# Two-layer gated scan with cell, ternary feed-forward, multi-level and windowed attention

A Trainium2 kernel in raw Bass, and a series of changes to it. Each change is traced through the code, then its result is given.

The sequence is cut into 32 chunks of 32 tokens, and the blocks of PE, ScalarE and VectorE walk 38 turns of 32 steps, so that scan, cell, projection, attention and tail work on different chunks in the same turn. In a scan step PE adds the recurrent product to one of the two PSUM banks `Z[0]` and `Z[1]`, ScalarE takes a tanh of the step's columns, and VectorE forms the new state; the semaphores `z`, `th` and `h` carry the chain, one increment each per step. While one bank is scanned, `bias_tensor` and `scan_input` fill columns 0 to 255 of the other for the next turn. `keep_warm` adds products of zeros to columns 256 to 511 of that other bank. The remaining stages share the banks `PB`, `FR`, `RG` and `OB` and are ordered by counted semaphores.

## The inputs

The reference program's inputs, by name, type and shape:

~~~text
L0_attn_a_x: float32 [4, 1024, 128]
L0_attn_a_gamma: float32 [128]
L0_attn_a_gWi: float32 [128, 128]
L0_attn_a_gWif: float32 [128, 128]
L0_attn_a_gWhf: float32 [128, 128]
L0_attn_a_gbhf: float32 [128]
L0_attn_a_lWi: float32 [2, 128, 128]
L0_attn_a_lWif: float32 [2, 128, 128]
L0_attn_a_lWhf: float32 [2, 128, 128]
L0_attn_a_lbhf: float32 [2, 128]
L0_attn_a_l_init_hidden: float32 [2, 128]
L0_attn_b_Wq: float32 [128, 128]
L0_attn_b_Wk: float32 [128, 128]
L0_attn_b_Wv: float32 [128, 128]
L0_attn_b_Wkl: float32 [128, 128]
L0_attn_b_Wvl: float32 [128, 128]
L0_attn_b_haar_Wk: float32 [4, 8, 8]
L0_attn_b_haar_Wv: float32 [4, 8, 8]
L0_attn_b_haar_scale: float32 [4]
L0_attn_b_Wg: float32 [128, 256]
L0_attn_b_bg: float32 [128]
L0_attn_b_Wgo: float32 [1, 128]
L0_attn_b_bgo: float32 [1]
L0_attn_b_Wo: float32 [128, 128]
L0_attn_b_bo: float32 [128]
L0_ffn_weight: float32 [128, 128]
~~~

## The kernel

This version passes the check below. Parts that the changes do not touch are left out, as marked.

~~~python
from contextlib import ExitStack
import concourse.bass as bass
from concourse import mybir
ALU = mybir.AluOpType
ACT = mybir.ActivationFunctionType
AX = mybir.AxisListType
F32 = mybir.dt.float32
BATCH, TOKENS, D = 4, 1024, 128
TC = 32
CHUNKS = TOKENS // TC
HEADS, DH = 16, 8
E9 = DH + 1
HG = 4
LEVELS = 5
LAG = 2
SCAN_TURNS = CHUNKS + LAG
FRONT = 3
PROJ = 4
ATTN = 5
TAIL = 6
TURNS = CHUNKS + TAIL
SV = BATCH * E9
VW = HEADS * SV
HALF = VW // 2
QW = HEADS * TC
OW = BATCH * HG * E9
NEG = -1.0e30
LN_EPS = 1.0e-5
ROUND = 1.5 * 2.0 ** 23
NORM_FLOOR = 1.0e-24 / D
MATS = ["i1", "f1", "r1", "i2", "f2", "r2", "gi", "gf", "gh", "wk", "wv", "qT", "klT", "vlT", "kT", "vT",
        "g1T", "g2T", "oT", "tern", "go"] + [f"hk{l}" for l in range(4)] + [f"hv{l}" for l in range(4)]
CONSTS = {"ident": 128, "means": LEVELS * 128, "causal": TC, "hmask": HEADS, "bmask": BATCH, "gmask": HG,
          "addmask": 3 * TC, "neghalf": 2, "ones": 128}
def build(nc, ins, out):
    with ExitStack() as ctx:
        def sb(name, shape):
            return ctx.enter_context(nc.sbuf_tensor(name, shape, F32))
        def ps(name, shape=(128, 512)):
            return ctx.enter_context(nc.psum_tensor(name, list(shape), F32))
        sems = {}
        def S(name):
            if name not in sems:
                sems[name] = ctx.enter_context(nc.semaphore(name))
            return sems[name]
        W = sb("W", [128, len(MATS) * 128])
        w = {n: W[:, 128 * k:128 * k + 128] for k, n in enumerate(MATS)}
        C = sb("C", [128, sum(CONSTS.values())])
        c_, at = {}, 0
        for n, k in CONSTS.items():
            c_[n] = C[:, at:at + k]
            at += k
        COLS = sb("COLS", [128, 12])
        ROWS = sb("ROWS", [2, 5 * 128 + 256])
        G1 = sb("G1", [128, 128])
        X = sb("X", [128, CHUNKS, 128])
        xn = sb("xn", [128, 128])
        XNT = sb("XNT", [128, CHUNKS, 128])
        GX = [sb(f"GX{p}", [128, 128]) for p in range(2)]
        HH = [sb(f"HH{p}", [128, TC + 1, 8, 2]) for p in range(2)]
        EF = [sb(f"EF{p}", [128, 8, 2]) for p in range(2)]
        TH = [sb(f"TH{p}", [128, 8, 2]) for p in range(2)]
        NH = [sb(f"NH{p}", [128, TC, 8]) for p in range(2)]
        TN = [sb(f"TN{p}", [128, TC, 8]) for p in range(2)]
        st = sb("st", [128, 6])
        sm = sb("sm", [128, 16])
        xl = sb("xl", [128, 128])
        wtmp = sb("wtmp", [128, 128])
        ws = sb("ws", [128, 18])
        hb = sb("hb", [128, 2])
        WL = sb("WL", [128, 6, BATCH * HG])
        WKL = W[:, 128 * MATS.index("hk0"):128 * MATS.index("hk0") + 512]
        WVL = W[:, 128 * MATS.index("hv0"):128 * MATS.index("hv0") + 512]
        lnb = {n: sb("ln_" + n, [128, 10]) for n in "abd"}
        VE = [sb(f"VE{p}", [128, LEVELS, HEADS, BATCH, E9]) for p in range(2)]
        VEL = [sb(f"VEL{p}", [128, HEADS, BATCH, E9]) for p in range(4)]
        KL = [sb(f"KL{p}", [128, 128]) for p in range(4)]
        KP = [sb(f"KP{p}", [128, 768]) for p in range(2)]
        KR = [sb(f"KR{p}", [128, 640]) for p in range(2)]
        QL = sb("QL", [128, BATCH, HEADS, TC])
        QG = [sb(f"QG{p}", [128, BATCH, HEADS, TC]) for p in range(2)]
        ST = sb("ST", [128, LEVELS, HEADS, BATCH, E9])
        DT = sb("DT", [128, LEVELS, HG * SV])
        qr = sb("qr", [128, 128])
        WARM_COLS = 256
        zeros = ctx.enter_context(nc.sbuf_tensor("zeros", [128, 256], mybir.dt.bfloat16))
        A = [sb(f"A{p}", [128, HEADS, TC]) for p in range(2)]
        SL, SR = sb("SL", [128, 3, HEADS, TC]), sb("SR", [128, 3, HEADS, TC])
        lmx, nmx = sb("lmx", [128, HEADS]), sb("nmx", [128, HEADS])
        RN, GO = sb("RN", [128, 96]), sb("GO", [128, 96, DH])
        GS, LT, GT, DF, h2s, xts, cd, la, laT, xb, gu, gu2, gt_, sg, ta, m2, mix, x3, ld, ldT = (
            sb(n, [128, 128]) for n in ("GS LT GT DF h2s xts cd la laT xb gu gu2 gt_ sg ta m2 mix x3 ld ldT").split())
        x4 = [sb(f"x4{p}", [128, 128]) for p in range(2)]
        ct = sb("ct", [128, 384])
        XM = sb("XM", [128, 640])
        EX = sb("EX", [128, 768])
        Z = [ps(f"Z{p}") for p in range(2)]
        PB = ps("PB")
        FR = ps("FR")
        RG = [ps(f"RG{p}") for p in range(2)]
        OB = ps("OB", (128, 2, 512))
        PN, PT, PE_ = PB[:, 0:256], PB[:, 256:384], PB[:, 384:512]
        ident, ones = c_["ident"], c_["ones"]
        zv = [Z[p][:, 0:256].rearrange("p (t l b) -> p t l b", l=2, b=4) for p in range(2)]
        pnv = PN.rearrange("p (t l b) -> p t l b", l=2, b=4)
        block = ctx.enter_context(nc.Block())
        def layers(i, j=None):
            return slice(0 if i < CHUNKS else 4, 8 if i >= LAG else 4)
        def turns(eng, body, last=None):
            for i in range(4):
                body(i, i % 2, i)
            with eng.Fori(4, CHUNKS - 3, 2) as i:
                for p in range(2):
                    body(i + p, p, 4)
            for i in range(CHUNKS - 2, TURNS):
                body(i, i % 2, i)
        def weights_vector(v):
            tern = w["tern"]
            v.wait_ge(S("mats"), 16)
            v.scalar_tensor_tensor(out=wtmp[:], in0=tern, scalar=-1.0, in1=tern, op0=ALU.mult, op1=ALU.max).then_inc(S("w1"), 1)
            v.wait_ge(S("w1"), 1)
            v.tensor_reduce(ws[:, 0:1], wtmp[:], AX.X, ALU.add).then_inc(S("w2"), 1)
            for n in ["hk0", "hk1", "hk2", "hk3", "hv0", "hv1", "hv2", "hv3"]:
                blk = w[n].rearrange("p (h e) -> p h e", e=DH)
                v.tensor_tensor(blk, blk, c_["hmask"].rearrange("p (h o) -> p h o", o=1).broadcast_to([128, HEADS, DH]),
                                ALU.mult).then_inc(S("w_blk"), 1)
            v.wait_ge(S("w_tot"), 1)
            v.tensor_scalar(ws[:, 1:2], PE_[:, 0:1], 1.0 / (D * D), LN_EPS, ALU.mult, ALU.max).then_inc(S("w3"), 1)
            v.wait_ge(S("w3"), 1)
            v.reciprocal(ws[:, 2:3], ws[:, 1:2]).then_inc(S("w4"), 1)
            v.wait_ge(S("w4"), 1)
            v.tensor_scalar(wtmp[:], tern, ws[:, 2:3], None, ALU.mult).then_inc(S("w5"), 1)
            v.wait_ge(S("w5"), 1)
            v.tensor_scalar(wtmp[:], wtmp[:], ROUND, None, ALU.add).then_inc(S("w5"), 1)
            v.wait_ge(S("w5"), 2)
# ... lines 136 to 164 left out
        def weights_tensor(pe):
            pe.wait_ge(S("w2"), 1)
            nc.tensor.matmul(PE_[:, 0:1], ones, ws[:, 0:1], start=True, stop=True).then_inc(S("w_tot"), 1)
            pe.wait_ge(S("w_blk"), 8)
            for n in range(4):
                nc.tensor.matmul(FR[:, 128 * n:128 * n + 128], w["wk"], w[f"hk{n}"], start=True, stop=True)
            for n in range(4):
                mm = nc.tensor.matmul(RG[0][:, 128 * n:128 * n + 128], w["wv"], w[f"hv{n}"], start=True, stop=True)
            mm.then_inc(S("w_lev"), 1)
        def weights_scalar(act):
            act.wait_ge(S("w6"), 2)
            nc.scalar.activation(ws[:, 8:12], ws[:, 4:8], ACT.Exp).then_inc(S("w_exp"), 1)
            act.wait_ge(S("w_lev"), 1)
            nc.scalar.copy(WKL, FR[:]).then_inc(S("w_kvl"), 1)
            nc.scalar.copy(WVL, RG[0][:]).then_inc(S("w_kvl"), 1)
        def wk_of(l):
            return w["kT"] if l == 0 else WKL[:, 128 * l - 128:128 * l]
        def wv_of(l):
            return w["vT"] if l == 0 else WVL[:, 128 * l - 128:128 * l]
        def ln_stats(v, c, tag, src, ready):
            v.wait_ge(S("v_init"), 2)
            v.wait_ge(S(ready), c + 1)
            v.bn_stats(lnb[tag][:, 0:6], src).then_inc(S(tag + "_st"), 1)
        def ln_aggregate(v, c, tag):
            v.wait_ge(S(tag + "_st"), c + 1)
            v.sem_inc(S("alone"), 1)
            v.bn_aggr(lnb[tag][:, 6:8], lnb[tag][:, 0:6]).then_inc(S(tag + "_ag"), 1)
        def ln_epsilon(v, c, tag):
            v.wait_ge(S(tag + "_ag"), c + 1)
            v.tensor_scalar(lnb[tag][:, 8:9], lnb[tag][:, 7:8], LN_EPS, None, ALU.add).then_inc(S(tag + "_ve"), 1)
        def ln_root(g, c, tag):
            g.wait_ge(S(tag + "_ve"), c + 1)
            g.tensor_tensor(lnb[tag][:, 9:10], lnb[tag][:, 8:9], c_["neghalf"][:, 0:1], ALU.pow)\
                .then_inc(S(tag + "_rs"), 1)
        def ln_apply(v, c, tag, src, dst, used):
            v.wait_ge(S(tag + "_rs"), c + 1)
            v.wait_ge(S(used), c)
            v.tensor_scalar(dst, src, lnb[tag][:, 6:7], lnb[tag][:, 9:10], ALU.subtract, ALU.mult)\
                .then_inc(S(tag + "_ln"), 1)
        def layers(i):
            return slice(0 if i < CHUNKS else 4, 8 if i >= LAG else 4)
        def scan_tensor(pe, i, p, ii, t):
            if ii or t:
                pe.wait_ge(S("h"), i * TC + t)
            else:
                pe.wait_ge(S("v_init"), 5)
            prev = HH[p][:, t, :, 1] if t else HH[1 - p][:, TC, :, 1]
            for lay in range(2):
                if layers(ii).start <= 4 * lay < layers(ii).stop:
                    for m in range(0, 128, 32):
                        mm = nc.tensor.matmul(Z[p][m:m + 32, 8 * t + 4 * lay:8 * t + 4 * lay + 4],
                                              w[f"r{lay + 1}"][:, m:m + 32], prev[:, 4 * lay:4 * lay + 4],
                                              start=False, stop=False, skip_group_check=True)
            mm.then_inc(S("z"), 1)
        def keep_warm(pe, p, n):
            for _ in range(n):
                nc.tensor.matmul(Z[1 - p][:, 256:256 + WARM_COLS], zeros[:, 0:128], zeros[:, 0:WARM_COLS], start=False,
                                 stop=False, skip_group_check=True)
        def scan_scalar(act, i, p, ii, t):
            cols = layers(ii)
            act.wait_ge(S("z"), i * TC + t + 1)
            nc.scalar.activation(TH[t % 2][:, cols, 1], Z[p][:, 8 * t + cols.start:8 * t + cols.stop],
                                 ACT.Tanh, scale=0.5).then_inc(S("th"), 1)
        def halves(v, n, hprev, nh, cols):
            v.scalar_tensor_tensor(out=EF[n % 2][:, cols, 0], in0=hprev[:, cols], scalar=-0.5, in1=nh[:, cols],
                                   op0=ALU.mult, op1=ALU.add)
            v.scalar_tensor_tensor(out=EF[n % 2][:, cols, 1], in0=hprev[:, cols], scalar=0.5, in1=nh[:, cols],
                                   op0=ALU.mult, op1=ALU.add).then_inc(S("ef"), 1)
        def scan_vector(v, i, p, ii, t):
            cols = layers(ii)
            flat = lambda a: a.rearrange("p a b -> p (a b)")
            v.wait_ge(S("th"), i * TC + t + 1)
            v.wait_ge(S("ef"), i * TC + t + 1)
            if t == 0 and ii >= LAG + 2:
                v.wait_ge(S("h2"), i - LAG - 1)
            v.tensor_tensor_scan(out=flat(HH[p][:, t + 1, cols, :]), data0=flat(TH[t % 2][:, cols, :]),
                                 data1=flat(EF[t % 2][:, cols, :]), initial=0.0, op0=ALU.mult,
                                 op1=ALU.add).then_inc(S("h"), 1)
            v.wait_ge(S("h"), i * TC + t + 1)
            if t < TC - 1:
                halves(v, t + 1, HH[p][:, t + 1, :, 1], NH[p][:, t + 1, :], cols)
            elif ii < SCAN_TURNS - 1:
                v.wait_ge(S("nh"), i + 2)
                halves(v, 0, HH[p][:, TC, :, 1], NH[1 - p][:, 0, :], layers(ii + 1))
        def norm_stats(v, c):
            v.bn_stats(st[:], X[:, c, :]).then_inc(S("n_st"), 1)
        def norm_aggregate(v, c):
            v.wait_ge(S("n_st"), c + 1)
            v.sem_inc(S("alone"), 1)
            v.bn_aggr(sm[:, 0:2], st[:]).then_inc(S("n_ag"), 1)
        def norm_epsilon(v, c):
            v.wait_ge(S("n_ag"), c + 1)
            v.tensor_scalar(sm[:, 2:3], sm[:, 1:2], LN_EPS, None, ALU.add).then_inc(S("n_ve"), 1)
        def norm_root(g, c):
            g.wait_ge(S("n_ve"), c + 1)
            g.tensor_tensor(sm[:, 3:4], sm[:, 2:3], c_["neghalf"][:, 0:1], ALU.pow).then_inc(S("n_rs"), 1)
        def norm_apply(v, c):
            v.wait_ge(S("n_rs"), c + 1)
            v.tensor_scalar(xl[:], X[:, c, :], sm[:, 0:1], sm[:, 3:4], ALU.subtract, ALU.mult).then_inc(S("n_xl"), 1)
            v.scalar_tensor_tensor(out=sm[:, 4:5], in0=sm[:, 1:2], scalar=sm[:, 3:4], in1=sm[:, 3:4],
                                   op0=ALU.mult, op1=ALU.mult).then_inc(S("n_v2"), 1)
        def norm_floor(v, c):
            v.wait_ge(S("n_v2"), c + 1)
            v.tensor_scalar(sm[:, 5:6], sm[:, 4:5], NORM_FLOOR, None, ALU.max).then_inc(S("n_mx"), 1)
        def norm_root_2(g, c):
            g.wait_ge(S("n_mx"), c + 1)
            g.tensor_tensor(sm[:, 6:7], sm[:, 5:6], c_["neghalf"][:, 0:1], ALU.pow).then_inc(S("n_rn"), 1)
# ... lines 272 to 278 left out
        def norm_residual(v, c):
            v.wait_ge(S("n_xn"), c + 1)
            v.wait_ge(S("n_r1"), c + 1)
            v.tensor_tensor(X[:, c, :], X[:, c, :], xn[:], ALU.add).then_inc(S("n_r2"), 1)
        def norm_tensor(pe, c, cc):
            pe.wait_ge(S("n_xn"), c + 1)
            if cc >= TAIL + 1:
                pe.wait_ge(S("x4"), c - TAIL)
            nc.tensor.transpose(PT, xn[:], ident).then_inc(S("n_t"), 1)
        def norm_scalar(act, c):
            act.wait_ge(S("n_t"), c + 1)
            nc.scalar.copy(XNT[:, c, :], PT).then_inc(S("n_xt"), 1)
        def bias_tensor(pe, q):
            for k in range(2):
                nc.tensor.matmul(Z[q][:, 128 * k:128 * k + 128], ROWS[0:2, 0:128], ROWS[0:2, 640 + 128 * k:768 + 128 * k],
                                 start=(k == 0), stop=False, skip_group_check=True)
        def scan_input(pe, j, jj, q, lay, cand):
            if lay == 0:
                if jj >= CHUNKS:
                    return
                pe.wait_ge(S("n_xt"), j + 1)
                rhs = XNT[:, j, :].rearrange("p (b t) -> p t b", b=BATCH)
            else:
                if jj < LAG:
                    return
                rhs = HH[q][:, 1:TC + 1, 0:4, 1]
            only = 1 if jj >= CHUNKS else 0
            if cand:
                mm = nc.tensor.matmul(pnv[:, :, lay, :], w[f"i{lay + 1}"], rhs, start=(lay == only), stop=False,
                                      skip_group_check=True)
                if lay == (1 if jj >= LAG else 0):
                    mm.then_inc(S("pre_mm"), 1)
            else:
                nc.tensor.matmul(zv[q][:, :, lay, :], w[f"f{lay + 1}"], rhs, start=False, stop=False,
                                 skip_group_check=True)
        def cand_scalar(act, j, jj, q, step):
            lo = layers(jj)
# ... lines 316 to 332 left out
        def cell_tensor(pe, c):
# ... lines 334 to 337 left out
            nc.tensor.matmul(FR[:, 0:128], h2s[:], w["gi"], start=True, stop=True)
            nc.tensor.matmul(FR[:, 128:256], ones[0:1, :], ROWS[0:1, 128:256], start=True, stop=False)
            nc.tensor.matmul(FR[:, 128:256], h2s[:], w["gf"], start=False, stop=False)
            nc.tensor.matmul(FR[:, 128:256], xts[:], w["gh"], start=False, stop=True).then_inc(S("cell_mm"), 1)
        def cell_scalar(act, c):
            act.wait_ge(S("cell_mm"), c + 1)
# ... lines 344 to 346 left out
        def cell_scalar_2(act, c):
            act.wait_ge(S("ct1"), c + 1)
            nc.scalar.activation(ct[:, 128:256], ct[:, 0:128], ACT.Tanh).then_inc(S("ct3"), 1)
        def cell_difference(v, c):
            v.wait_ge(S("ct2"), c + 1)
            v.wait_ge(S("ct3"), c + 1)
            v.tensor_tensor(cd[:], ct[:, 128:256], FR[:, 256:384], ALU.subtract).then_inc(S("cd1"), 1)
        def cell_gated(v, c):
            v.wait_ge(S("cd1"), c + 1)
            v.scalar_tensor_tensor(out=cd[:], in0=ct[:, 256:384], scalar=1.0, in1=cd[:], op0=ALU.add,
                                   op1=ALU.mult).then_inc(S("cd2"), 1)
        def cell_residual(v, c):
            v.wait_ge(S("cd2"), c + 1)
            v.scalar_tensor_tensor(out=X[:, c, :], in0=cd[:], scalar=0.5, in1=X[:, c, :], op0=ALU.mult,
                                   op1=ALU.add).then_inc(S("x1"), 1)
# ... lines 362 to 367 left out
        def ffn1_scalar(act, c):
            act.wait_ge(S("t1"), c + 1)
            nc.scalar.copy(laT[:], FR[:, 256:384]).then_inc(S("t1_out"), 1)
# ... lines 371 to 375 left out
        def ffn1_residual(v, c):
            v.wait_ge(S("y1"), c + 1)
            v.tensor_tensor(X[:, c, :], X[:, c, :], FR[:, 384:512], ALU.add).then_inc(S("x2"), 1)
# ... lines 379 to 397 left out
        def xm_(l):
            return XM[:, 128 * l:128 * l + 128]
# ... lines 400 to 421 left out
        def queries_copy(act, c):
            act.wait_ge(S("pa"), c + 1)
            nc.scalar.copy(qr[:], FR[:, 0:128]).then_inc(S("qr"), 1)
# ... lines 425 to 440 left out
        def exponential(act, c, first):
            act.wait_ge(S("mna" if first else "mnb"), c + 1)
            part = EX[:, 0:512] if first else EX[:, 512:768]
            nc.scalar.activation(part, part, ACT.Exp).then_inc(S("ea" if first else "eb"), 1)
# ... lines 445 to 464 left out
        def gate_x_tensor(pe, c):
            pe.wait_ge(S("phi_a"), c + 1)
            nc.tensor.matmul(FR[:, 0:128], w["g1T"], xm_(0), start=True, stop=True).then_inc(S("gx_mm"), 1)
# ... lines 468 to 484 left out
        def local_scalar(act, c, k):
            act.wait_ge(S("mnb"), c + 1)
            nc.scalar.copy(KL[k][:], FR[:, 256:384]).then_inc(S("kl"), 1)
            expand_values(act, FR[:, 384:512], VEL[k]).then_inc(S("vl"), 1)
# ... lines 489 to 515 left out
        def blocks_of(cc):
            return min(cc, 2) + 1
        def use_of(c, cc, what, n):
            R = blocks_of(cc)
# ... lines 520 to 561 left out
        def ring_ready(v, c, cc, what, n):
            use, bank = use_of(c, cc, what, n)
            v.wait_ge(S("ring_mm"), use + 1)
            return RG[bank]
        def increase_vector(v, c, cc, n):
# ... lines 567 to 569 left out
            L = 3 - n
# ... lines 571 to 584 left out
        def out_of(n):
            return OB[:, n // 3, OW * (n % 3):OW * (n % 3) + OW].rearrange("p (b g e) -> p b g e", b=BATCH, e=E9)
        def past_tensor(pe, c, cc, k, l):
# ... lines 588 to 592 left out
            for b in range(BATCH):
                for i in range(HG):
                    m = nc.tensor.matmul(out_of(l)[TC * i:TC * i + TC, b, :, :], KP[k % 2][:, TC * b:TC * b + TC],
                                         ST[:, l, HG * i:HG * i + HG, b, :], start=l % 3 == 0 and b == 0, stop=False,
                                         skip_group_check=True)
            m.then_inc(S("past"), 1)
        def mask_vector(v, c, cc, l):
# ... lines 600 to 605 left out
        def own_tensor(pe, c, cc, k, l):
            pe.wait_ge(S("ring_read"), use_of(c, cc, "s", l)[0] + 1)
            pe.wait_ge(S("ve3") if l < 4 else S("ve4"), c + 1)
            for g in range(HG):
                for i in range(HG):
                    m = nc.tensor.matmul(out_of(l)[TC * i:TC * i + TC, :, g, :], A[l % 2][:, HG * i + g, :],
                                         VE[k % 2][:, l, HG * i + g, :, :],
                                         start=l % 3 == 0 and cc == 0 and g == 0, stop=True, skip_group_check=True)
            m.then_inc(S("av"), 1)
        def local_mask(v, c, cc, r):
# ... lines 616 to 636 left out
        def local_shift(v, c):
            v.wait_ge(S("lm"), 2 * c + 2)
            v.tensor_scalar(nmx[:], lmx[:], -(DH ** -0.5), None, ALU.mult).then_inc(S("nm"), 1)
# ... lines 640 to 653 left out
        def local_tensor(pe, c, cc, k, r):
# ... lines 655 to 657 left out
            for g in range(HG):
                for i in range(HG):
                    m = nc.tensor.matmul(out_of(LEVELS)[TC * i:TC * i + TC, :, g, :], SL[:, r, HG * i + g, :],
                                         VEL[(k - r) % 4][:, HG * i + g, :, :], start=False, stop=True,
                                         skip_group_check=True)
            if r == blocks_of(cc) - 1:
                m.then_inc(S("avl"), 1)
# ... lines 665 to 683 left out
        def levels_sum(v, c):
            v.wait_ge(S("go"), c + 1)
            v.tensor_reduce(GS[:], go[:, 0:LEVELS, :].rearrange("p l q -> p q l"), AX.X, ALU.add).then_inc(S("gs"), 1)
        def outputs_turn(v, c):
            v.transpose(LT[:], go[:, LEVELS, :]).then_inc(S("ltr"), 1)
            v.wait_ge(S("gs"), c + 1)
            v.transpose(GT[:], GS[:]).then_inc(S("gtr"), 1)
        def difference(v, c):
            v.wait_ge(S("gtr"), c + 1)
            v.wait_ge(S("ltr"), c + 1)
            v.tensor_tensor(DF[:], LT[:], GT[:], ALU.subtract).then_inc(S("df"), 1)
        def gate_tensor(pe, c, cc):
            pe.wait_ge(S("df"), c + 1)
            pe.wait_ge(S("tn1"), c + TAIL + 1 if cc + TAIL < SCAN_TURNS else SCAN_TURNS)
            nc.tensor.matmul(PE_, w["g2T"], DF[:], start=True, stop=True).then_inc(S("gh"), 1)
        def gate_sum(v, c, p):
            v.wait_ge(S("gh"), c + 1)
            v.tensor_tensor(gu[:], PE_, GX[p][:], ALU.add).then_inc(S("gu"), 1)
        def gate_tanh(act, c):
            act.wait_ge(S("gu"), c + 1)
            nc.scalar.activation(gt_[:], gu[:], ACT.Tanh, scale=0.5, bias=hb[:, 0:1]).then_inc(S("gth"), 1)
        def gate_biased(v, c):
            v.wait_ge(S("gu"), c + 1)
            v.tensor_scalar(gu2[:], gu[:], COLS[:, 2:3], None, ALU.add).then_inc(S("gu2"), 1)
        def gate_silu(v, c):
            v.wait_ge(S("gu2"), c + 1)
            v.wait_ge(S("gth"), c + 1)
            v.scalar_tensor_tensor(out=sg[:], in0=gt_[:], scalar=1.0, in1=gu2[:], op0=ALU.add,
                                   op1=ALU.mult).then_inc(S("sg"), 1)
        def alpha_tensor(pe, c):
            pe.wait_ge(S("sg"), c + 1)
            nc.tensor.matmul(PE_, w["go"], sg[:], start=True, stop=True).then_inc(S("al"), 1)
        def alpha_scalar(act, c):
            act.wait_ge(S("al"), c + 1)
            nc.scalar.activation(ta[:], PE_, ACT.Tanh, scale=0.25, bias=hb[:, 1:2]).then_inc(S("ta"), 1)
        def mix_gated(v, c):
            v.wait_ge(S("ta"), c + 1)
            v.scalar_tensor_tensor(out=m2[:], in0=ta[:], scalar=1.0, in1=DF[:], op0=ALU.add, op1=ALU.mult)\
                .then_inc(S("m2"), 1)
        def mix_sum(v, c):
            v.wait_ge(S("m2"), c + 1)
            v.scalar_tensor_tensor(out=mix[:], in0=m2[:], scalar=0.5, in1=GT[:], op0=ALU.mult, op1=ALU.add)\
                .then_inc(S("mix"), 1)
        def output_tensor(pe, c):
            pe.wait_ge(S("mix"), c + 1)
            nc.tensor.matmul(PE_, ones[0:1, :], ROWS[0:1, 256:384], start=True, stop=False)
            nc.tensor.matmul(PE_, mix[:], w["oT"], start=False, stop=True).then_inc(S("po"), 1)
        def output_residual(v, c):
            v.wait_ge(S("po"), c + 1)
            v.tensor_tensor(x3[:], PE_, X[:, c, :], ALU.add).then_inc(S("x3"), 1)
        def ffn2_transpose(pe, c):
            pe.wait_ge(S("d_ln"), c + 1)
            nc.tensor.transpose(PE_, ld[:], ident).then_inc(S("t2"), 1)
        def ffn2_scalar(act, c):
            act.wait_ge(S("t2"), c + 1)
            nc.scalar.copy(ldT[:], PE_).then_inc(S("t2_out"), 1)
        def ffn2_tensor(pe, c):
            pe.wait_ge(S("t2_out"), c + 1)
            nc.tensor.matmul(PE_, ldT[:], w["tern"], start=True, stop=True).then_inc(S("y2"), 1)
        def ffn2_residual(v, c, k):
            v.wait_ge(S("y2"), c + 1)
            v.wait_ge(S(f"out{k % 2}"), 32 * (c - k % 2) + 16)
            v.tensor_tensor(x4[k % 2][:], PE_, x3[:], ALU.add).then_inc(S("x4"), 1)
        def store(sp, c, k):
            sp.wait_ge(S("x4"), c + 1)
            for b in range(BATCH):
                sp.dma_start(out[b].rearrange("(c t) d -> t c d", t=TC)[:, c, :], x4[k % 2][TC * b:TC * b + TC, :])\
                    .then_inc(S(f"out{k % 2}"), 16)
        WARM = [3]*TC
        FIRST, LAST = 7, CHUNKS - 1
        def turns(eng, body):
            for i in range(FIRST):
                body(i, i % 4, i)
            with eng.Fori(FIRST, LAST - 3, 4) as i:
                for n in range(4):
                    body(i + n, (FIRST + n) % 4, FIRST)
            for i in range(LAST, TURNS):
                body(i, i % 4, i)
        def alive(ii, lag):
            return 0 <= ii - lag < CHUNKS
        @block.tensor
        def _(pe):
            pe.wait_ge(S("consts"), 48)
            for p in range(2):
                pe.wait_ge(S(f"out{p}"), 16)
            pe.wait_ge(S("mats"), 16)
            pe.wait_ge(S("zeros"), 1)
            for p in range(2):
                nc.tensor.matmul(Z[p][:, 256:512], zeros[:, 0:128], zeros[:], start=True, stop=False,
                                 skip_group_check=True)
            norm_tensor(pe, 0, 0)
            bias_tensor(pe, 0)
            scan_input(pe, 0, 0, 0, 0, False)
            scan_input(pe, 0, 0, 0, 0, True)
            weights_tensor(pe)
            def turn(i, m, ii):
                p, kp, ka = m % 2, (m - PROJ) % 4, (m - ATTN) % 4
                front, proj, attn, tail = (alive(ii, x) for x in (FRONT, PROJ, ATTN, TAIL))
                f, q, c, e = i - FRONT, i - PROJ, i - ATTN, i - TAIL
                qq, cc, ee = ii - PROJ, ii - ATTN, ii - TAIL
                for t in range(TC):
                    if ii < SCAN_TURNS:
                        scan_tensor(pe, i, p, ii, t)
                        keep_warm(pe, p, WARM[t])
                    if ii + 1 < CHUNKS and t == 22:
                        norm_tensor(pe, i + 1, ii + 1)
                    if ii + 1 < SCAN_TURNS:
                        if t == 22:
                            bias_tensor(pe, 1 - p)
                        if t == 23:
                            scan_input(pe, i + 1, ii + 1, 1 - p, 1, False)
                        if t == 24:
                            scan_input(pe, i + 1, ii + 1, 1 - p, 0, False)
                        if t == 25:
                            scan_input(pe, i + 1, ii + 1, 1 - p, 0, True)
                            scan_input(pe, i + 1, ii + 1, 1 - p, 1, True)
                    if tail:
                        if t == 3:
                            gate_tensor(pe, e, ee)
                        if t == 7:
                            alpha_tensor(pe, e)
                        if t == 11:
                            output_tensor(pe, e)
                        if t == 18:
                            ffn2_transpose(pe, e)
                        if t == 20:
                            ffn2_tensor(pe, e)
                    if proj and t == 12:
                        gate_x_tensor(pe, q)
                    if front:
                        if t == 0:
                            cell_tensor(pe, f)
                        if t == 12:
                            ffn1_transpose(pe, f)
                        if t == 14:
                            ffn1_tensor(pe, f)
                        if t == 23:
                            means_tensor(pe, f, 0)
                        if t == 25:
                            means_tensor(pe, f, 1)
                    if proj:
                        if t == 4:
                            values_tensor(pe, q, qq)
                        if t == 7:
                            queries_tensor(pe, q)
                        if t == 16:
                            keys_tensor(pe, q, qq)
                        if t == 20:
                            rows_tensor(pe, q, qq, kp, 0)
                        if t == 28:
                            rows_tensor(pe, q, qq, kp, 1)
                    if attn:
                        R = blocks_of(cc)
# ... lines 837 to 850 left out
        def _(act):
            act.wait_ge(S("v_init"), 2)
            norm_scalar(act, 0)
            for n in range(3):
                cand_scalar(act, 0, 0, 0, n)
            weights_scalar(act)
            def turn(i, m, ii):
                p, kp = m % 2, (m - PROJ) % 4
                front, proj, attn, tail = (alive(ii, x) for x in (FRONT, PROJ, ATTN, TAIL))
                f, q, c, e = i - FRONT, i - PROJ, i - ATTN, i - TAIL
                cc = ii - ATTN
                for t in range(TC):
                    if ii < SCAN_TURNS:
                        scan_scalar(act, i, p, ii, t)
                    if ii + 1 < CHUNKS and t == 23:
                        norm_scalar(act, i + 1)
                    if ii + 1 < SCAN_TURNS and t in (27, 28, 29):
                        cand_scalar(act, i + 1, ii + 1, 1 - p, t - 27)
                    if tail:
                        if t == 5:
                            gate_tanh(act, e)
                        if t == 8:
                            alpha_scalar(act, e)
                        if t == 19:
                            ffn2_scalar(act, e)
                    if proj and t == 13:
                        gate_x_scalar(act, q, ii - PROJ, kp)
                    if front:
                        if t == 1:
                            cell_scalar(act, f)
                        if t == 2:
                            cell_scalar_2(act, f)
                        if t == 13:
                            ffn1_scalar(act, f)
                        if t == 24:
                            means_scalar(act, f, 0)
                        if t == 26:
                            means_scalar(act, f, 1)
                    if proj:
                        if t in (5, 6):
                            values_scalar(act, q, kp, (2 * t - 10, 2 * t - 9))
                        if t == 8:
                            queries_copy(act, q)
                        if t in (8, 9, 10, 11):
                            queries_expand(act, q, ii - PROJ, range(4 * t - 32, 4 * t - 28))
                        if t == 9:
                            exponential(act, q, True)
                        if t == 17:
                            local_scalar(act, q, kp)
                        if t == 18:
                            exponential(act, q, False)
                        if t in (21, 22):
                            rows_scalar(act, q, kp, t - 21)
                        if t == 29:
                            rows_scalar(act, q, kp, 2)
                    if attn and t in (15, 16, 17, 18):
                        local_exp(act, c, cc, range(4 * t - 60, 4 * t - 56))
            turns(act, turn)
        @block.vector
        def _(v):
            for p in range(2):
                v.memset(TH[p][:], 0.0).then_inc(S("v_init"), 1)
            v.memset(zeros[:], 0.0).then_inc(S("zeros"), 1)
            v.wait_ge(S("consts"), 48)
            for p in range(2):
                v.wait_ge(S(f"out{p}"), 16)
            for l in range(2):
                v.tensor_scalar(HH[1][:, TC, 4 * l:4 * l + 4, 1], ones[:, 0:4], COLS[:, l:l + 1], None,
                                ALU.mult).then_inc(S("v_init"), 1)
            v.tensor_scalar(G1[:], G1[:], 1.0, None, ALU.add).then_inc(S("v_init"), 1)
            v.wait_ge(S("x_in"), 64)
            norm_stats(v, 0)
            norm_aggregate(v, 0)
            norm_epsilon(v, 0)
            norm_apply(v, 0)
            norm_floor(v, 0)
            v.wait_ge(S("v_init"), 5)
            norm_rms(v, 0)
            norm_residual(v, 0)
            v.wait_ge(S("nh"), 1)
            halves(v, 0, HH[1][:, TC, :, 1], NH[0][:, 0, :], slice(0, 4))
            weights_vector(v)
            def turn(i, m, ii):
                p, kp, ke = m % 2, (m - PROJ) % 4, (m - TAIL) % 4
                front, proj, attn, tail = (alive(ii, x) for x in (FRONT, PROJ, ATTN, TAIL))
                f, q, c, e = i - FRONT, i - PROJ, i - ATTN, i - TAIL
                cc = ii - ATTN
                for t in range(TC):
                    if ii < SCAN_TURNS:
                        scan_vector(v, i, p, ii, t)
                    if ii + 1 < CHUNKS:
                        if t == 1:
                            norm_stats(v, i + 1)
                        if t == 2:
                            norm_aggregate(v, i + 1)
                        if t == 3:
                            norm_epsilon(v, i + 1)
                        if t == 5:
                            norm_apply(v, i + 1)
                        if t == 7:
                            norm_floor(v, i + 1)
                        if t == 11:
                            norm_rms(v, i + 1)
                        if t == 13:
                            norm_residual(v, i + 1)
                    if tail:
                        if t == 0:
                            levels_sum(v, e)
                        if t == 1:
                            outputs_turn(v, e)
                        if t == 2:
                            difference(v, e)
# ... lines 963 to 1009 left out
                    if proj:
# ... lines 1011 to 1014 left out
                        if t == 17:
                            minimum(v, q, False)
                        if t == 19:
                            features(v, q, kp, False)
                    if attn:
                        R = blocks_of(cc)
# ... lines 1021 to 1044 left out
        def _(g):
            g.wait_ge(S("consts"), 48)
            norm_root(g, 0)
            norm_root_2(g, 0)
            def turn(i, m, ii):
                p, kp = m % 2, (m - PROJ) % 4
                front, proj, attn, tail = (alive(ii, x) for x in (FRONT, PROJ, ATTN, TAIL))
                f, q, c, e = i - FRONT, i - PROJ, i - ATTN, i - TAIL
                cc = ii - ATTN
                if attn and cc >= 1 or tail:
                    g.wait_ge(S("st"), 8 * c)
                if front:
                    copy_states(g, i, f, 1 - p)
                if ii + 1 < CHUNKS:
                    norm_root(g, i + 1)
                    norm_root_2(g, i + 1)
                if front:
                    ln_root(g, f, "a")
                if proj:
                    queries_pool(g, q, kp, (0, 1, 2, 3))
                if tail:
                    ln_root(g, e, "d")
                if front:
                    ln_root(g, f, "b")
                if attn:
                    if front:
                        g.wait_ge(S("b_rs"), f + 1)
                    else:
                        g.wait_ge(S("d_rs"), e + 1)
                    for n in range(2):
                        state_pool(g, c, cc, n)
            turns(g, turn)
        @block.sync
        def _(sp):
            sp.dma_start(C[:], ins["consts"]).then_inc(S("consts"), 16)
            for b in range(BATCH):
                sp.dma_start(X[TC * b:TC * b + TC, :, :],
                             ins["x"][b].rearrange("(c t) d -> t c d", t=TC)).then_inc(S("x_in"), 16)
            sp.dma_start(G1[:], ins["gamma_rows"]).then_inc(S("consts"), 16)
            sp.dma_start(COLS[:], ins["cols"]).then_inc(S("consts"), 16)
            sp.dma_start(ROWS[0:1, :], ins["rows"][0:1, :]).then_inc(S("out0"), 16)
            sp.dma_start(ROWS[1:2, :], ins["rows"][1:2, :]).then_inc(S("out1"), 16)
            sp.dma_start(W[:], ins["mats"]).then_inc(S("mats"), 16)
            def turn(i, m, ii):
                if alive(ii, TAIL):
                    store(sp, i - TAIL, (m - TAIL) % 4)
            turns(sp, turn)
            for p in range(2):
                sp.wait_ge(S(f"out{p}"), 32 * CHUNKS + 16)
def kernel(**inputs):
# ... lines 1095 to 1098 left out
    A, B_ = "L0_attn_a_", "L0_attn_b_"
# ... lines 1100 to 1112 left out
    cols = np.concatenate([a[A + "l_init_hidden"].T, a[B_ + "bg"].reshape(D, 1),
                           np.broadcast_to(a[B_ + "bgo"].reshape(1, 1), (D, 1)),
                           np.broadcast_to(a[B_ + "haar_scale"].reshape(1, 4), (D, 4)),
                           np.zeros((D, 4), np.float32)], axis=1)
    rows = np.zeros((2, 5 * 128 + 256), np.float32)
    rows[0:2, 0:128] = a[A + "lbhf"]
    rows[0, 128:256] = a[A + "gbhf"]
    rows[0, 256:384] = a[B_ + "bo"]
    rows[:, 640:896] = np.tile(np.repeat(np.eye(2, dtype=np.float32), BATCH, axis=1), (1, TC))
    s, t = np.arange(TC)[:, None], np.arange(TC)[None, :]
    means = np.zeros((128, LEVELS, 128), np.float32)
    for l in range(LEVELS):
        size = 2 ** l
# ... lines 1126 to 1128 left out
    causal = np.tile((s <= t).astype(np.float32), (BATCH, 1))
    add = np.concatenate([np.where(s <= t, 0.0, NEG), np.zeros((TC, TC)), np.where(s > t, 0.0, NEG)], axis=1)
    consts = np.concatenate([np.eye(128), means.reshape(128, -1), causal,
                             np.repeat(np.eye(HEADS), DH, axis=0), np.repeat(np.eye(BATCH), TC, axis=0),
                             np.tile(np.repeat(np.eye(HG), DH, axis=0), (HG, 1)),
                             np.tile(add, (BATCH, 1)), np.full((128, 2), -0.5), np.ones((128, 128))],
                            axis=1).astype(np.float32)
    arrays = {"x": a[A + "x"], "gamma_rows": np.ascontiguousarray(np.broadcast_to(a[A + "gamma"][None], (128, D))),
              "cols": np.ascontiguousarray(cols), "rows": rows, "mats": mats, "consts": np.ascontiguousarray(consts)}
    nc = bacc.Bacc("TRN2", target_bir_lowering=False, num_devices=1)
    ins = {n: nc.dram_tensor("in_" + n, v.shape, mybir.dt.from_np(v.dtype), kind="ExternalInput").ap()
           for n, v in arrays.items()}
    out = nc.dram_tensor("out_0", (BATCH, TOKENS, D), F32, kind="ExternalOutput").ap()
# ... lines 1142 to 1145 left out
~~~

## The check

Each version is built for the chip and then run in the instruction-level simulator with its race detector on. The run must end, and the outputs must be finite and agree with the reference within bounds. A version can fail by a data race (a PSUM bank conflict among them), a semaphore race, a deadlock, NaN or inf, wrong values, a read of memory that it has not written, or a refusal by the build. The simulator fills memory that was never written with NaN and refuses most reads of bytes that still belong to an earlier tile.

## Change 1, to the kernel above

~~~diff
--- before.py
+++ after.py
@@ -82,8 +82,6 @@
         ST = sb("ST", [128, LEVELS, HEADS, BATCH, E9])
         DT = sb("DT", [128, LEVELS, HG * SV])
         qr = sb("qr", [128, 128])
-        WARM_COLS = 256
-        zeros = ctx.enter_context(nc.sbuf_tensor("zeros", [128, 256], mybir.dt.bfloat16))
         A = [sb(f"A{p}", [128, HEADS, TC]) for p in range(2)]
         SL, SR = sb("SL", [128, 3, HEADS, TC]), sb("SR", [128, 3, HEADS, TC])
         lmx, nmx = sb("lmx", [128, HEADS]), sb("nmx", [128, HEADS])
@@ -216,10 +214,6 @@
                                               w[f"r{lay + 1}"][:, m:m + 32], prev[:, 4 * lay:4 * lay + 4],
                                               start=False, stop=False, skip_group_check=True)
             mm.then_inc(S("z"), 1)
-        def keep_warm(pe, p, n):
-            for _ in range(n):
-                nc.tensor.matmul(Z[1 - p][:, 256:256 + WARM_COLS], zeros[:, 0:128], zeros[:, 0:WARM_COLS], start=False,
-                                 stop=False, skip_group_check=True)
         def scan_scalar(act, i, p, ii, t):
             cols = layers(ii)
             act.wait_ge(S("z"), i * TC + t + 1)
@@ -767,10 +761,6 @@
             for p in range(2):
                 pe.wait_ge(S(f"out{p}"), 16)
             pe.wait_ge(S("mats"), 16)
-            pe.wait_ge(S("zeros"), 1)
-            for p in range(2):
-                nc.tensor.matmul(Z[p][:, 256:512], zeros[:, 0:128], zeros[:], start=True, stop=False,
-                                 skip_group_check=True)
             norm_tensor(pe, 0, 0)
             bias_tensor(pe, 0)
             scan_input(pe, 0, 0, 0, 0, False)
@@ -784,7 +774,6 @@
                 for t in range(TC):
                     if ii < SCAN_TURNS:
                         scan_tensor(pe, i, p, ii, t)
-                        keep_warm(pe, p, WARM[t])
                     if ii + 1 < CHUNKS and t == 22:
                         norm_tensor(pe, i + 1, ii + 1)
                     if ii + 1 < SCAN_TURNS:
@@ -910,7 +899,6 @@
         def _(v):
             for p in range(2):
                 v.memset(TH[p][:], 0.0).then_inc(S("v_init"), 1)
-            v.memset(zeros[:], 0.0).then_inc(S("zeros"), 1)
             v.wait_ge(S("consts"), 48)
             for p in range(2):
                 v.wait_ge(S(f"out{p}"), 16)
~~~

The change removes `keep_warm`, its `zeros` buffer and memset, the wait on `S("zeros")`, and the two opening matmuls with `start=True` into `Z[p][:, 256:512]`. Two things are to be checked: whether `bias_tensor` alone puts the written-bits of `Z[q][:, 0:256]` into the state that `scan_input` and `scan_tensor` need, and whether every remaining PE step is ordered without the wait on `S("zeros")`.

`bias_tensor` writes `Z[q][:, 0:128]` with `start=(k == 0)` true and then `Z[q][:, 128:256]` with it false, each on 128 partitions. `Z[q]` is 512 fp32 wide, one bank. The Trainium skill's page "PSUM — Partial Sum Buffer" states that such a first matmul clears the bits of the whole bank on the quadrants it writes, and that a later one overwrites where a bit is clear. After the pair, columns 0 to 255 hold the bias with their bits set, so `scan_input` and `scan_tensor`, both `start=False`, add to it. `scan_scalar` reads up to column 8·31 + 8 = 256, exclusive.

`S("zeros")` had one increment and one wait, and both are gone. `v_init` still receives five: two `TH` memsets, two `HH[1]` writes, one on `G1`. Before the turns `norm_tensor` waits for `n_xn`, `scan_input` for `n_xt`, `weights_tensor` for `w2` and `w_blk`; `ROWS` and `W` are covered by `out0`, `out1` and `mats` at 16. `scan_tensor` then waits for `v_init` at 5 and afterwards for `h`.

Verdict: it passes the check.

Result: the version passed the check.

## Change 2, to the kernel above

~~~diff
--- before.py
+++ after.py
@@ -749,7 +749,7 @@
             for b in range(BATCH):
                 sp.dma_start(out[b].rearrange("(c t) d -> t c d", t=TC)[:, c, :], x4[k % 2][TC * b:TC * b + TC, :])\
                     .then_inc(S(f"out{k % 2}"), 16)
-        WARM = [3]*TC
+        WARM = [12]*TC
         FIRST, LAST = 7, CHUNKS - 1
         def turns(eng, body):
             for i in range(FIRST):
~~~

The change raises every entry of `WARM` from 3 to 12, so that `keep_warm` issues twelve matmuls on `zeros` after each `scan_tensor` step. Two things are to be checked: whether these writes to `Z[1 - p][:, 256:512]` leave the sums and written-bits of columns 0 to 255 untouched, and whether `scan_scalar` has finished with `Z[1 - p]` before a turn's first one.

`keep_warm` writes `Z[1 - p][:, 256:256 + WARM_COLS]`, columns 256 to 511, with `start=False`. Such a matmul clears no written-bit and sets bits only in the columns it writes. `bias_tensor` covers columns 0 to 255, `zv` is cut from `Z[p][:, 0:256]`, and the last scan column is 8·31 + 7 = 255. After `bias_tensor` at `t == 22`, steps 23 to 31 issue 9·12 = 108 warm matmuls. The first puts 0 into its own columns and the rest add 0; columns 0 to 255 keep sums and bits.

At `t = 0` of turn `i`, `scan_tensor` waits for `S("h")` at 32i. `scan_vector` gives that increment behind its wait for `S("th")` at 32i, which `scan_scalar` raises when its last read of `Z[1 - p]` is complete. In turn 0 no scan step has read `Z[1]` yet. ScalarE returns to the bank only at `z` = 32(i + 1) + 1, raised by a matmul later in PE's program; the Trainium skill's page "TensorE: Matmul & The Clock Gate" states that matmuls complete in program order.

Verdict: it passes the check.

Result: the version passed the check.

## Change 3, on top of change 1

~~~diff
--- before.py
+++ after.py
@@ -82,6 +82,8 @@
         ST = sb("ST", [128, LEVELS, HEADS, BATCH, E9])
         DT = sb("DT", [128, LEVELS, HG * SV])
         qr = sb("qr", [128, 128])
+        WARM_COLS = 64
+        zeros = ctx.enter_context(nc.sbuf_tensor("zeros", [128, 128], mybir.dt.bfloat16))
         A = [sb(f"A{p}", [128, HEADS, TC]) for p in range(2)]
         SL, SR = sb("SL", [128, 3, HEADS, TC]), sb("SR", [128, 3, HEADS, TC])
         lmx, nmx = sb("lmx", [128, HEADS]), sb("nmx", [128, HEADS])
@@ -214,6 +216,10 @@
                                               w[f"r{lay + 1}"][:, m:m + 32], prev[:, 4 * lay:4 * lay + 4],
                                               start=False, stop=False, skip_group_check=True)
             mm.then_inc(S("z"), 1)
+        def keep_warm(pe, p, n):
+            for _ in range(n):
+                nc.tensor.matmul(Z[1 - p][:, 256:256 + WARM_COLS], zeros[:, 0:128], zeros[:, 0:WARM_COLS], start=True,
+                                 stop=True, skip_group_check=True)
         def scan_scalar(act, i, p, ii, t):
             cols = layers(ii)
             act.wait_ge(S("z"), i * TC + t + 1)
@@ -743,7 +749,7 @@
             for b in range(BATCH):
                 sp.dma_start(out[b].rearrange("(c t) d -> t c d", t=TC)[:, c, :], x4[k % 2][TC * b:TC * b + TC, :])\
                     .then_inc(S(f"out{k % 2}"), 16)
-        WARM = [3]*TC
+        WARM = [12]*TC
         FIRST, LAST = 7, CHUNKS - 1
         def turns(eng, body):
             for i in range(FIRST):
@@ -766,6 +772,7 @@
             scan_input(pe, 0, 0, 0, 0, False)
             scan_input(pe, 0, 0, 0, 0, True)
             weights_tensor(pe)
+            pe.wait_ge(S("zeros"), 1)
             def turn(i, m, ii):
                 p, kp, ka = m % 2, (m - PROJ) % 4, (m - ATTN) % 4
                 front, proj, attn, tail = (alive(ii, x) for x in (FRONT, PROJ, ATTN, TAIL))
@@ -774,6 +781,7 @@
                 for t in range(TC):
                     if ii < SCAN_TURNS:
                         scan_tensor(pe, i, p, ii, t)
+                        keep_warm(pe, p, WARM[t])
                     if ii + 1 < CHUNKS and t == 22:
                         norm_tensor(pe, i + 1, ii + 1)
                     if ii + 1 < SCAN_TURNS:
@@ -899,6 +907,7 @@
         def _(v):
             for p in range(2):
                 v.memset(TH[p][:], 0.0).then_inc(S("v_init"), 1)
+            v.memset(zeros[:], 0.0).then_inc(S("zeros"), 1)
             v.wait_ge(S("consts"), 48)
             for p in range(2):
                 v.wait_ge(S(f"out{p}"), 16)
~~~

The change puts back `keep_warm` with a narrower `zeros`, 64 columns, twelve matmuls a step and `start=True, stop=True`, and waits on `S("zeros")` just before the turns. Two things are to be checked: whether `zeros` is fully written before its first read and covers both operand slices, and whether the written-bits that `bias_tensor` and `scan_input` set in `Z[1 - p]` last until `scan_tensor` accumulates there.

`v.memset(zeros[:], 0.0)` writes all 128 columns of `zeros` and raises `S("zeros")` to 1. PE passes `pe.wait_ge(S("zeros"), 1)` once, ahead of turn 0, and `keep_warm` reads `zeros[:, 0:128]` and `zeros[:, 0:WARM_COLS]`, 128 and 64 columns. The operands are written and covered.

`keep_warm` now has `start=True` on 128 partitions of `Z[1 - p]`, which clears the written-bits of that whole bank, columns 0 to 255 included. `bias_tensor` fills the bank at `t == 22`. At `t = 23` twelve clears run before `scan_input` for layer 1, and at `t = 24` twelve more before layer 0, so each finds clear bits and overwrites the bias. Steps 25 to 31 clear another 84 times.

In the next turn `scan_tensor`, with `start=False`, therefore replaces each column by the recurrent product alone. `scan_scalar` takes its tanh without bias or input. Turn 0 is spared, because its warm matmuls go to `Z[1]`; layer 0 is wrong from turn 1, and layer 1 from turn 2, which carries chunk 0. The outputs are finite and wrong from the first chunk on.

Verdict: it gives wrong values.

Result: the version gave wrong values.

~~~text
output 0 (4, 1024, 128): relative error 6.356e-02 (under 2e-2 is asked for); farthest at (0, 8, 98): -1.5796310901641846 for 0.8530266880989075
~~~

## Change 4, to the kernel above

~~~diff
--- before.py
+++ after.py
@@ -784,7 +784,7 @@
                 for t in range(TC):
                     if ii < SCAN_TURNS:
                         scan_tensor(pe, i, p, ii, t)
-                        keep_warm(pe, p, WARM[t])
+                    keep_warm(pe, p, WARM[t])
                     if ii + 1 < CHUNKS and t == 22:
                         norm_tensor(pe, i + 1, ii + 1)
                     if ii + 1 < SCAN_TURNS:
~~~

The change moves the call of `keep_warm` out of the `if ii < SCAN_TURNS:` block, so it also runs in the turns after the scan has ended. Two things are to be checked: whether the last `scan_scalar` read of `Z[1 - p]` is ordered before the matmuls that no `scan_tensor` wait precedes, and whether nothing in those turns needs the contents or written-bits of either `Z` bank.

`SCAN_TURNS` is 34 and `TURNS` is 38, so turn 33 is the last with a scan. There `p` is 1, and step 31 makes `scan_scalar` wait for `z` at 33·32 + 32 = 1088 and read `Z[1][:, 252:256]`. In turn 34 `p` is 0, and `keep_warm` writes `Z[1][:, 256:512]`.

The line that puts such a write behind the reads is `pe.wait_ge(S("h"), i * TC + t)` in `scan_tensor`, 1088 for turn 34. `scan_tensor` stays under `if ii < SCAN_TURNS:`, so that wait is never executed, and the moved call is the first thing turn 34 does at `t = 0`. PE raises `z` to 1088, issues its warm matmuls on `Z[0]`, and goes on to those on `Z[1]` while ScalarE's last read may still be open. The columns differ, but the Trainium skill's page "PSUM — Partial Sum Buffer" lists a PE write and a ScalarE read in one bank and quadrant as a collision.

The contents do not matter: `scan_scalar`, `bias_tensor` and `scan_input` are guarded out of turns 34 to 37. The unordered access to `Z[1]` is a data race.

Verdict: it fails with a data race.

Result: the version failed with a data race.

~~~text
PsumBankConflict: PSUM bank conflict (core 0): Activation READ(Z1) and the earlier PE WRITE(Z1) both use PSUM bank 1, partitions 0-31, and nothing orders them: the earlier instruction is PE instruction #20115 and engine Activation is only synchronized with PE instructions through #20109. Two engines may not access one 2048-byte PSUM bank within the same 32-partition quadrant at the same time, reads included and whether or not their bytes overlap (here partitions 0-127 on PE and 0-127 on Activation): the bank is one single-ported RAM per partition and the hardware does not arbitrate. On trn2 the NEFF runs to completion and NRT reports TRAINIUM_NC_ERROR_TYPE_PSUM_COLLISION (NRT_EXEC_COMPLETED_WITH_ERR, code 1004), a colliding read can return corrupted data and a colliding Activation or DVE write is mostly dropped; measured for every pairing of a PE write, an Activation read or write and a DVE read or write in one block, clean across quadrants and across banks. Order the two with a semaphore wait, or put them on different banks. (neuron-cc's scheduler fences such pairs, in a pass concourse does not run; Tile serializes the accesses to each PSUM bank.)
[cut]
~~~
